# A change to a kernel

A Trainium2 kernel in raw Bass. Each change is traced through the code before it is run; then its result is given, and at the end why.

## The inputs

From the reference program:

~~~python
kernel_name = 'mk_decoder_postln_d1_seqx_r4_3c1b0a'
~~~

The reference program's inputs, by name, type and shape:

~~~text
x: float32 [16, 256, 256]
ctx_1024: float32 [16, 256, 256]
L0_attn_Wq: float32 [256, 256]
L0_attn_bq: float32 [256]
L0_attn_Wk: float32 [256, 256]
L0_attn_bk: float32 [256]
L0_attn_Wv: float32 [256, 256]
L0_attn_bv: float32 [256]
L0_attn_Wo: float32 [256, 256]
L0_attn_bo: float32 [256]
L0_xattn_in_proj_w: float32 [768, 256]
L0_xattn_in_proj_b: float32 [768]
L0_xattn_out_proj_w: float32 [256, 256]
L0_xattn_out_proj_b: float32 [256]
L0_ffn_router_weight: float32 [32, 256]
L0_ffn_router_bias: float32 [32]
L0_ffn_gate_w: float32 [32, 128, 256]
L0_ffn_up_w: float32 [32, 128, 256]
L0_ffn_down_w: float32 [32, 256, 128]
L0_ffn_shared_gate_w: float32 [256, 256]
L0_ffn_shared_up_w: float32 [256, 256]
L0_ffn_shared_down_w: float32 [256, 256]
~~~

## The kernel

This version passes the check below. Parts that the changes do not touch are left out, as marked.

~~~python
import numpy as np
import concourse.bass as bass
from concourse import mybir
from contextlib import ExitStack
P = 128
D = 256
DK = D // P
S = 256
T = S // P
H, HD = 16, 16
CH = 64
NP = H // 2
E, EI = 32, 128
GRP, GE = 4, E // 4
TOPK, TOPG = 4, 2
SH = 256
ROUTE_SCALE = 2.5
LN_EPS = 1e-5
BIG = 1e30
RW = D + 2
UNROLL = 8
ROWS = 16
YS = 4
FT = 2
STEPS = 8
WORD = 6
VW = 2 * 2 * HD
SEMAPHORES = (
    "a_gb", "a_hg", "a_k", "a_pT", "a_pr", "a_prT", "a_q", "a_sc", "a_sh", "a_tanh", "a_v",
    "a_vo", "a_x2T", "a_xbT", "a_yb", "a_z", "g_iota", "g_own", "g_row", "g_rs1", "g_rs2", "g_xc", "g_xc2", "ld_base", "ld_cT",
    "ld_const", "ld_w", "ld_we", "ld_x", "ld_xT", "p_av1", "p_av2", "p_down", "p_gu", "p_hbT", "p_k",
    "p_out2", "p_pT", "p_prT", "p_q", "p_r", "p_rank", "p_router", "p_s1", "p_s2", "p_setup", "p_shin",
    "p_shout", "p_tab", "p_v", "p_vo", "p_x1T", "p_x2T", "p_xbT", "p_z", "st_base", "st_row",
    "v_acc", "v_const", "v_hb", "v_hb1", "v_hbT", "v_hs", "v_idx", "v_key", "v_msel", "v_mx", "v_mxh", "v_nblk", "v_o",
    "v_onehot", "v_own", "v_pT", "v_pre1", "v_pre2", "v_r", "v_rd", "v_rep", "v_row", "v_setup", "v_sh",
    "v_tab", "v_th", "v_ve1", "v_ve2", "v_x1", "v_x1T", "v_x2", "v_zrow", "st_zrow",
    "a_norm", "g_frs", "g_sum", "v_fve", "v_nmr", "v_sum", *(f"{n}{u}" for n in ("ld_f", "st_out") for u in range(STEPS)),
    *(f"ld_row{u}" for u in range(ROWS)), *(f"st_y{u}" for u in range(YS)))
def shapes(nseq):
    n = nseq * S
    blocks = n * TOPK // P + E
    blocks = -(-blocks // UNROLL) * UNROLL
    return n, P + n, blocks
def constants(nseq):
    n, region, blocks = shapes(nseq)
    p = np.arange(P)
    table = blocks + UNROLL
    parts = [
        np.eye(P),
        (p[:, None] < p[None, :]),
        np.ones((P, P)),
        (p[:, None] // HD % 2 == np.arange(2)[None]),
        (p[:, None] // CH == (np.arange(VW) // (2 * HD) + np.arange(VW) // HD)[None] % 2),
        np.tile(np.arange(E) * region + P + 1.0, (P, 1)),
        (p[:, None] <= np.arange(E)[None]),
        np.tile(np.arange(table), (P, 1)),
        p[:, None],
        n * TOPK + np.arange(blocks)[None, :] * P + p[:, None],
    ]
    at, out = 0, {}
    for name, a in zip(("ident", "before", "ones", "headmask", "ownkeys", "region", "upto", "blockno", "part", "nowhere"), parts):
        out[name] = (at, a.shape[1])
        at += a.shape[1]
    return out, np.concatenate([a.astype(np.float32) for a in parts], axis=1)
def build(nc, d, out):
    F32, I32 = mybir.dt.float32, mybir.dt.int32
    ALU, ACT, AX = mybir.AluOpType, mybir.ActivationFunctionType, mybir.AxisListType
    nseq = d["x"].shape[0]
    N, REGION, BLOCKS = shapes(nseq)
    CC, _ = constants(nseq)
    TABLE = BLOCKS + UNROLL
    TILES = N // P
    routed = nc.dram_tensor("routed", (E * REGION, RW), F32).ap()
    y = nc.dram_tensor("y", (TOPK * N + BLOCKS * P, D), F32).ap()
    base = nc.dram_tensor("base", (N, D), F32).ap()
    ctx = ExitStack()
    with ctx:
        def sb(name, shape, dt=F32):
            return ctx.enter_context(nc.sbuf_tensor(f"{name}_tile", shape, dt))
        def sem(name):
            return ctx.enter_context(nc.semaphore(name))
        bank = [ctx.enter_context(nc.psum_tensor(f"bank{b}", [P, 512], F32)) for b in range(8)]
        const = sb("const", [P, sum(w for _, w in CC.values())])
        def c(name, rows=P):
            at, w = CC[name]
            return const[0:rows, at:at + w]
        ident = c("ident")
# ... lines 88 to 108 left out
        upto = sb("upto", [E, 1])
# ... lines 110 to 115 left out
        def sa(name, shape, dt=F32):
            return ctx_a.enter_context(nc.sbuf_tensor(f"{name}_tile", shape, dt))
# ... lines 118 to 132 left out
        prT = sa("prT", [P, T, T, P])
        xc = sa("xc", [P, T, D])
        st1 = sa("st1", [P, T, 6])
        ag1 = sa("ag1", [P, T, 2])
        ve1 = sa("ve1", [P, T])
        rs1 = sa("rs1", [P, T])
        x1 = sa("x1", [P, T, D])
        x1T = sa("x1T", [P, DK, S])
        half_neg = sa("half_neg", [P, T])
        qT = sa("qT", [P, DK, S])
        kM = sa("kM", [P, DK, S // CH, 2, CH])
        vM = sa("vM", [P, T, NP, VW])
        mxh = sa("mxh", [P, 4, T, 2, 2])
        sh = sa("sh", [P, 4, T, 4 * CH])
        pT = sa("pT", [P, T, NP, P])
        rden = sa("rden", [P, DK * S])
        oT = sa("oT", [P, DK, S])
        xc2 = sa("xc2", [P, T, D])
        st2 = sa("st2", [P, T, 6])
        ag2 = sa("ag2", [P, T, 2])
        ve2 = sa("ve2", [P, T])
        rs2 = sa("rs2", [P, T])
        row = sa("row", [P, TOPK, T, RW])
        x2 = sa("x2", [P, T, D])
        x2T = sa("x2T", [P, DK, S])
        hs = sa("hs", [P, DK, S])
        hsT = sa("hsT", [P, DK, S])
        acc_sb = sa("acc_sb", [P, T, D])
        sc = sa("sc", [P, T, E])
        sfc = sa("sfc", [P, T, E])
        g8 = sa("g8", [P, T, GRP, 8])
# ... lines 164 to 202 left out
        SEM = {name: sem(name) for name in SEMAPHORES}
        def after(e, semaphore, value):
            if value > 0:
                e.wait_ge(semaphore, value)
        class Own:
            def __init__(self, e, name):
                self.e, self.name, self.n = e, name, 0
            def __call__(self, ins):
                self.n += 1
                ins.then_inc(SEM[self.name], 1)
                self.e.wait_ge(SEM[self.name], self.n)
        def number(turn, u):
            return turn * UNROLL + u
        def experts(e, turn):
            out = []
            for j in range(2):
                w = e.value_load(words[0:1, bass.ds(turn, 1), j], min_val=0, max_val=E ** WORD - 1)
                out += [w // E ** v % E for v in range(WORD)]
            return out
        blk = ctx.enter_context(nc.Block())
        def turns():
            for t in range(nseq + 3):
                yield [t - part if 0 <= t - part < nseq else None for part in range(4)]
        def transpose(e, o, i):
            return e.transpose(o, i, ident)
# ... lines 228 to 266 left out
        def pe_vo(e, i):
            e.wait_ge(SEM["a_z"], i + 1)
            for t in range(T):
                for k in range(DK):
                    m = e.matmul(bank[0][:, t * D:(t + 1) * D], xT[:, k, t * P:(t + 1) * P], g_vo[:, k, :],
                                 start=k == 0, stop=k == DK - 1)
            m.then_inc(SEM["p_vo"], 1)
        def pe_scores1(e, i):
            e.wait_ge(SEM["a_z"], i + 1)
            e.wait_ge(SEM["v_r"], i + 1)
            for t in range(T):
                for k in range(DK):
                    m = e.matmul(bank[1][:, t * S:(t + 1) * S], zT[:, k, t * P:(t + 1) * P], xT[:, k, :],
                                 start=k == 0, stop=k == DK - 1)
            m.then_inc(SEM["p_s1"], 1)
        def pe_prT(e, i):
            e.wait_ge(SEM["a_pr"], i + 1)
            e.wait_ge(SEM["a_vo"], i + 1)
            for t in range(T):
                for u in range(T):
                    m = transpose(e, bank[0][:, (t * T + u) * P:(t * T + u + 1) * P], pr[:, t, u * P:(u + 1) * P])
            m.then_inc(SEM["p_prT"], 1)
        def pe_av1(e, i):
            e.wait_ge(SEM["a_prT"], i + 1)
            for t in range(T):
                for u in range(T):
                    m = e.matmul(bank[1][:, t * D:(t + 1) * D], prT[:, t, u, :], vo[:, u, :],
                                 start=u == 0, stop=u == T - 1)
            m.then_inc(SEM["p_av1"], 1)
        def pe_x1T(e, i):
            e.wait_ge(SEM["v_x1"], i + 1)
            for k in range(DK):
                for t in range(T):
                    m = transpose(e, bank[0][:, k * S + t * P:k * S + (t + 1) * P], x1[:, t, k * P:(k + 1) * P])
            m.then_inc(SEM["p_x1T"], 1)
        def pe_kv(e, i):
            e.wait_ge(SEM["ld_cT"], 16 * (i + 1))
# ... lines 304 to 310 left out
            for t in range(T):
                for h in range(2):
                    for k in range(DK):
                        m = e.matmul(bank[3 + t][:, h * P:(h + 1) * P],
                                     cT[:, k, t, h:h + 2, :].rearrange("p a c -> p (a c)"),
                                     w_cross[:, k, 2, :].rearrange("p (n h d) -> p n h d", h=2, d=HD)[:, :, h, :],
                                     start=k == 0, stop=k == DK - 1)
            m.then_inc(SEM["p_v"], 1)
        def pe_q(e, i):
            e.wait_ge(SEM["v_x1T"], i + 1)
            after(e, SEM["v_pre2"], i)
            for db in range(DK):
                for k in range(DK):
                    m = e.matmul(bank[5][:, db * S:(db + 1) * S], w_cross[:, k, 0, db * P:(db + 1) * P], x1T[:, k, :],
                                 start=k == 0, stop=k == DK - 1)
            m.then_inc(SEM["p_q"], 1)
        def pe_scores2(e, i):
            e.wait_ge(SEM["a_q"], i + 1)
            e.wait_ge(SEM["a_k"], i + 1)
            e.wait_ge(SEM["a_v"], i + 1)
            for t in range(T):
                for hf in range(DK):
# ... lines 333 to 339 left out
            m.then_inc(SEM["p_s2"], 1)
        def pe_pT(e, i):
            e.wait_ge(SEM["v_sh"], T * (i + 1))
            for t in range(T):
                e.wait_ge(SEM["a_sh"], T * i + t + 1)
                for hf in range(DK):
                    for j in range(4):
                        m = transpose(e, bank[2 + 2 * t + hf][:, j * P:(j + 1) * P], sh[:, j, t, hf * P:(hf + 1) * P])
                    m.then_inc(SEM["p_pT"], 1)
        def pe_av2(e, i):
            for t in range(T):
                e.wait_ge(SEM["a_pT"], 2 * i + t + 1)
                e.wait_ge(SEM["v_pT"], 2 * i + t + 1)
                for g in range(DK):
                    for a in range(2):
                        own = slice(a * 2 * HD, (a + 1) * 2 * HD)
                        at = slice(g * S + t * P + a * CH, g * S + t * P + (a + 1) * CH)
                        for j in range(4):
                            e.matmul(bank[2][32 * j:32 * j + 32, at], vM[:, t, 4 * g + j, own],
                                     pT[:, t, 4 * g + j, a * CH:(a + 1) * CH], start=True, stop=True)
                        for j in range(4):
                            m = e.matmul(bank[3][32 * j:32 * j + 32, at], c("ownkeys")[:, own],
                                         pT[:, t, 4 * g + j, a * CH:(a + 1) * CH], start=True, stop=True)
            m.then_inc(SEM["p_av2"], 1)
        def pe_out2(e, i):
            e.wait_ge(SEM["v_o"], i + 1)
            for t in range(T):
                for k in range(DK):
                    m = e.matmul(bank[5][:, t * D:(t + 1) * D], oT[:, k, t * P:(t + 1) * P], w_cross[:, k, 3, :],
                                 start=k == 0, stop=k == DK - 1)
            m.then_inc(SEM["p_out2"], 1)
        def pe_x2T(e, i):
            e.wait_ge(SEM["v_x2"], i + 1)
            after(e, SEM["v_key"], i)
            for k in range(DK):
                for t in range(T):
                    m = transpose(e, bank[6][:, k * S + t * P:k * S + (t + 1) * P], x2[:, t, k * P:(k + 1) * P])
            m.then_inc(SEM["p_x2T"], 1)
        def pe_router(e, i):
            e.wait_ge(SEM["a_x2T"], i + 1)
            after(e, SEM["v_acc"], i)
            e.wait_ge(SEM["ld_w"], 16 * 3)
            for t in range(T):
                for k in range(DK):
                    m = e.matmul(bank[7][:, t * E:(t + 1) * E], x2T[:, k, t * P:(t + 1) * P], w_router[:, k, :],
                                 start=k == 0, stop=k == DK - 1)
            m.then_inc(SEM["p_router"], 1)
        def pe_shared_in(e, i):
            for h in range(2):
                if h == 1:
                    e.wait_ge(SEM["a_sc"], i + 1)
                for b in range(DK):
                    for k in range(DK):
                        m = e.matmul(bank[6 + h][:, b * S:(b + 1) * S],
                                     w_shared_in[:, k, h * SH + b * P:h * SH + (b + 1) * P], x2T[:, k, :],
                                     start=k == 0, stop=k == DK - 1)
                m.then_inc(SEM["p_shin"], 1)
        def pe_shared_out(e, i):
            e.wait_ge(SEM["v_hs"], i + 1)
            for t in range(T):
                for k in range(DK):
                    m = e.matmul(bank[7][:, t * D:(t + 1) * D], hsT[:, k, t * P:(t + 1) * P], w_shared_out[:, k, :],
                                 start=k == 0, stop=k == DK - 1)
            m.then_inc(SEM["p_shout"], 1)
        def pe_rank(e, i):
            e.wait_ge(SEM["v_msel"], i + 1)
            f = lambda a: a[:, :, :].rearrange("p t x -> p (t x)")
            e.matmul(bank[6][:, 0:T * E], c("before"), f(msel), start=True, stop=False)
            m = e.matmul(bank[6][:, 0:T * E], c("ones"), f(macc), start=False, stop=True)
            m.then_inc(SEM["p_rank"], 1)
        def pe_tables(e):
            e.wait_ge(SEM["v_key"], nseq)
            e.wait_ge(SEM["v_acc"], nseq)
            e.matmul(bank[7][0:E, 0:1], macc[:, 0, :], c("ones")[:, 0:1], start=True, stop=True)\
                .then_inc(SEM["p_tab"], 1)
            e.wait_ge(SEM["v_nblk"], 1)
            e.matmul(bank[7][0:E, 1:2], c("upto", E), nblk[:, :], start=True, stop=True).then_inc(SEM["p_tab"], 1)
            e.wait_ge(SEM["v_onehot"], 1)
            e.matmul(bank[5][0:1, 0:TABLE], counts[:, :], onehot[:, :], start=True, stop=True)
            e.matmul(bank[6][0:1, 0:TABLE], c("ones", E)[:, 0:1], past[:, :], start=True, stop=True)
            e.matmul(bank[6][0:1, TABLE:2 * TABLE], nblk[:, :], past[:, :], start=True, stop=True)\
                .then_inc(SEM["p_tab"], 1)
            e.wait_ge(SEM["v_tab"], 1)
            e.matmul(bank[5][:, 0:BLOCKS], c("ones", 1), tab[:, 3, 0:BLOCKS], start=True, stop=True)\
                .then_inc(SEM["p_tab"], 1)
        def pe_xbT(e, b, u):
            n = number(b, u)
            e.wait_ge(SEM[f"ld_row{n % ROWS}"], 16 * (n // ROWS + 1))
            after(e, SEM["a_xbT"], n - 1)
            for k in range(DK):
                m = transpose(e, bank[u % 2][:, k * P:(k + 1) * P], rowsb[n % ROWS][:, k * P:(k + 1) * P])
            m.then_inc(SEM["p_xbT"], 1)
        def pe_gu(e, b, u, w):
            n = number(b, u)
            e.wait_ge(SEM["a_xbT"], n + 1)
            after(e, SEM["v_hb"], n - 1)
            for k in range(DK):
                m = e.matmul(bank[2 + u % 2][:, 0:2 * EI], xbT[u % 2][:, k * P:(k + 1) * P],
                             w_flat[:, bass.ds(w * 3 * D + k * D, D)], start=k == 0, stop=k == DK - 1)
            m.then_inc(SEM["p_gu"], 1)
        def pe_hbT(e, b, u):
            n = number(b, u)
            e.wait_ge(SEM["v_hb"], n + 1)
            transpose(e, bank[4 + u % 2][:, 0:P], hb[u % 2][:, :]).then_inc(SEM["p_hbT"], 1)
        def pe_down(e, b, u, w):
            n = number(b, u)
            e.wait_ge(SEM["v_hbT"], n + 1)
            after(e, SEM["a_yb"], n - 1)
            e.matmul(bank[6 + u % 2][:, 0:D], hbT[u % 2][:, :], w_flat[:, bass.ds(w * 3 * D + 2 * D, D)],
                     start=True, stop=True).then_inc(SEM["p_down"], 1)
        GROUPS = TILES // FT
        def flat(a):
            return a.rearrange("p t d -> p (t d)")
        def sync_out(e):
            for a in range(YS):
                e.wait_ge(SEM[f"st_y{a}"], 16 * BLOCKS // YS)
            for g in range(GROUPS):
                u = g % STEPS
                after(e, SEM[f"st_out{u}"], 16 * (g // STEPS))
                e.dma_start(f4[u][:, :, :, :],
                            y[0:TOPK * N, :].rearrange("(k p j) d -> p k j d", k=TOPK, p=P)
                            [:, :, g * FT:(g + 1) * FT, :]).then_inc(SEM[f"ld_f{u}"], 16)
# ... lines 462 to 477 left out
            def means(g):
                u, n = g % STEPS, g // STEPS + 1
                e.wait_ge(SEM["g_frs"], g + 1)
                e.scalar_tensor_tensor(fnmr[u][:, :], fag[u][:, :, 0], -1.0, frs[u][:, :], ALU.mult, ALU.mult)\
                    .then_inc(SEM["v_nmr"], 1)
# ... lines 483 to 488 left out
            def sums(g):
                u, n = g % STEPS, g // STEPS + 1
                if g == 0:
                    e.wait_ge(SEM["ld_base"], 16)
                e.wait_ge(SEM[f"ld_f{u}"], 16 * n)
                e.tensor_tensor(flat(f4[u][:, 2, :, :]), flat(f4[u][:, 2, :, :]), flat(f4[u][:, 3, :, :]), ALU.add)\
                    .then_inc(SEM["g_own"], 1)
                e.wait_ge(SEM["g_own"], g + 1)
                e.tensor_tensor(flat(f4[u][:, 2, :, :]), flat(f4[u][:, 2, :, :]),
                                flat(base_sb[:, g * FT:(g + 1) * FT, :]), ALU.add).then_inc(SEM["g_sum"], 1)
            def power(g):
                u, n = g % STEPS, g // STEPS + 1
                e.wait_ge(SEM["v_fve"], g + 1)
                e.tensor_tensor(frs[u][:, :], fve[u][:, :], fhalf[:, :], ALU.pow).then_inc(SEM["g_frs"], 1)
# ... lines 503 to 521 left out
        def _(e):
            pe_setup(e)
            for i0, i1, i2, i3 in turns():
# ... lines 525 to 537 left out
                    pe_scores2(e, i1)
                if i0 is not None:
                    pe_vo(e, i0)
                if i2 is not None:
                    pe_router(e, i2)
                if i0 is not None:
                    pe_prT(e, i0)
                if i1 is not None:
                    pe_pT(e, i1)
                if i0 is not None:
                    pe_av1(e, i0)
                if i1 is not None:
                    pe_av2(e, i1)
                if i2 is not None:
                    pe_shared_in(e, i2)
                if i0 is not None:
                    pe_x1T(e, i0)
                if i1 is not None:
                    pe_out2(e, i1)
                if i2 is not None:
                    pe_shared_out(e, i2)
            pe_tables(e)
            e.wait_ge(SEM["ld_we"], 16 * nseq)
            first = experts(e, 0)
            pe_xbT(e, 0, 0)
            pe_xbT(e, 0, 1)
            pe_gu(e, 0, 0, first[0])
            pe_xbT(e, 0, 2)
            pe_gu(e, 0, 1, first[1])
            pe_xbT(e, 0, 3)
            pe_gu(e, 0, 2, first[2])
            pe_hbT(e, 0, 0)
            for turn in range(BLOCKS // UNROLL):
                b = turn
                w = experts(e, turn)
                for u in range(UNROLL):
# ... lines 574 to 580 left out
                    pe_down(e, b, u, w[u])
        def copy(e, o, i, done):
            e.activation(o, i, ACT.Copy).then_inc(SEM[done], 1)
        def act_z(e, i):
            e.wait_ge(SEM["p_z"], i + 1)
            after(e, SEM["p_s1"], i)
            for k in range(DK):
                m = e.activation(zT[:, k, :], bank[0][:, k * S:(k + 1) * S], ACT.Identity, bias=g_bias[:, k, 0:1])
            m.then_inc(SEM["a_z"], 1)
        def act_kv(e, i):
            e.wait_ge(SEM["p_k"], i + 1)
            after(e, SEM["p_s2"], i)
            for k in range(DK):
                for hh in range(2):
                    places = slice(0, 4, 3) if hh == 0 else slice(1, 3)
                    m = e.activation(
                        kM[:, k, :, :, :].rearrange("p (t a) h c -> p t (a h) c", a=2)[:, :, places, :],
                        bank[2][:, k * S:(k + 1) * S].rearrange("p (t a c) -> p t a c", a=2, c=CH),
                        ACT.Identity, scale=c("headmask")[:, hh:hh + 1], bias=bk_masked[:, k, hh:hh + 1])
            m.then_inc(SEM["a_k"], 1)
            e.wait_ge(SEM["p_v"], i + 1)
            after(e, SEM["p_av2"], i)
            for t in range(T):
                for hh in range(2):
                    for a in range(2):
                        rows = slice((a ^ hh) * CH, ((a ^ hh) + 1) * CH)
                        at = (2 * a + hh) * HD
                        m = e.activation(vM[rows, t, :, at:at + HD],
                                         bank[3 + t][rows, hh * P:(hh + 1) * P].rearrange("p (n d) -> p n d", d=HD),
                                         ACT.Copy)
            m.then_inc(SEM["a_v"], 1)
        def act_vo(e, i):
            e.wait_ge(SEM["p_vo"], i + 1)
            after(e, SEM["p_av1"], i)
            copy(e, vo[:, :, :].rearrange("p t d -> p (t d)"), bank[0][:, :], "a_vo")
        def act_tanh(e, i):
            e.wait_ge(SEM["p_s1"], i + 1)
            after(e, SEM["v_th"], i)
            for t in range(T):
                e.activation(t1[:, t, :], bank[1][:, t * S:(t + 1) * S], ACT.Tanh, scale=0.5, bias=r_half[:, t:t + 1])
                m = e.activation(t2[:, t, :], bank[1][:, t * S:(t + 1) * S], ACT.Tanh, bias=r_sb[:, t:t + 1])
            m.then_inc(SEM["a_tanh"], 1)
        def act_pr(e, i):
            e.wait_ge(SEM["v_mx"], i + 1)
            after(e, SEM["p_prT"], i)
            for t in range(T):
                m = e.activation(pr[:, t, :], th[:, t, :], ACT.Exp, scale=0.1, bias=nmx[:, t:t + 1],
                                 accum_out=den[:, t:t + 1])
            m.then_inc(SEM["a_pr"], 1)
        def act_prT(e, i):
            e.wait_ge(SEM["p_prT"], i + 1)
            after(e, SEM["p_av1"], i)
            copy(e, prT[:, :, :, :].rearrange("p a b c -> p (a b c)"), bank[0][:, :], "a_prT")
        def act_q(e, i):
            e.wait_ge(SEM["p_q"], i + 1)
            after(e, SEM["p_s2"], i)
            for k in range(DK):
                m = e.activation(qT[:, k, :], bank[5][:, k * S:(k + 1) * S], ACT.Identity,
                                 bias=b_cross[:, k, 0:1])
            m.then_inc(SEM["a_q"], 1)
        def act_sh(e, i):
            for t in range(T):
                e.wait_ge(SEM["v_sh"], T * i + t + 1)
                e.activation(sh[:, :, t, :], sh[:, :, t, :], ACT.Exp, scale=HD ** -0.5).then_inc(SEM["a_sh"], 1)
        def act_pT(e, i):
            for t in range(T):
                e.wait_ge(SEM["p_pT"], 4 * i + 2 * t + 1)
                after(e, SEM["p_av2"], i)
                copy(e, pT[:, t, 0:4, :].rearrange("p a b -> p (a b)"), bank[2 + 2 * t][:, :], "a_pT")
        def act_x2T(e, i):
            e.wait_ge(SEM["p_x2T"], i + 1)
            after(e, SEM["p_shin"], T * i)
            copy(e, x2T[:, :, :].rearrange("p a b -> p (a b)"), bank[6][:, :], "a_x2T")
        def act_sc(e, i):
            e.wait_ge(SEM["p_router"], i + 1)
            after(e, SEM["v_msel"], i)
            e.activation(sc[:, :, :].rearrange("p a b -> p (a b)"), bank[7][:, 0:T * E], ACT.Tanh, scale=0.5)\
                .then_inc(SEM["a_sc"], 1)
        def act_gates(e, i):
            e.wait_ge(SEM["p_shin"], 2 * i + 1)
            after(e, SEM["v_hs"], i)
            e.activation(hs[:, :, :].rearrange("p a b -> p (a b)"), bank[6][:, :], ACT.Tanh, scale=0.5)\
                .then_inc(SEM["a_hg"], 1)
        def act_xbT(e, b, u):
            n = number(b, u)
            e.wait_ge(SEM["p_xbT"], n + 1)
            after(e, SEM["p_gu"], n - 1)
            copy(e, xbT[u % 2][:, :], bank[u % 2][:, 0:D], "a_xbT")
        def act_gb(e, b, u):
            n = number(b, u)
            e.wait_ge(SEM["p_gu"], n + 1)
            after(e, SEM["v_hb"], n - 1)
            e.activation(gb[u % 2][:, :], bank[2 + u % 2][:, 0:EI], ACT.Tanh, scale=0.5).then_inc(SEM["a_gb"], 1)
        def act_yb(e, b, u):
            n = number(b, u)
            e.wait_ge(SEM["p_down"], n + 1)
            after(e, SEM[f"st_y{n % YS}"], 16 * (n // YS))
            e.activation(yb[n % YS][:, :], bank[6 + u % 2][:, 0:D], ACT.Copy, scale=rowsb[n % ROWS][:, D:D + 1])\
                .then_inc(SEM["a_yb"], 1)
        @blk.scalar
        def _(e):
            e.wait_ge(SEM["v_setup"], 1)
            for i0, i1, i2, i3 in turns():
                if i1 is not None:
# ... lines 685 to 690 left out
                    act_x2T(e, i2)
                if i0 is not None:
                    act_tanh(e, i0)
                if i0 is not None:
                    act_vo(e, i0)
                if i0 is not None:
                    act_pr(e, i0)
                if i2 is not None:
                    act_sc(e, i2)
                if i1 is not None:
                    act_sh(e, i1)
                if i0 is not None:
                    act_prT(e, i0)
                if i1 is not None:
                    act_pT(e, i1)
                if i2 is not None:
                    act_gates(e, i2)
            e.wait_ge(SEM["v_tab"], 1)
            act_xbT(e, 0, 0)
            act_xbT(e, 0, 1)
            act_gb(e, 0, 0)
            act_xbT(e, 0, 2)
            act_gb(e, 0, 1)
            act_xbT(e, 0, 3)
            act_gb(e, 0, 2)
            for turn in range(BLOCKS // UNROLL):
                b = turn
                for u in range(UNROLL):
                    left = BLOCKS - number(b, u)
                    if left > 4:
                        act_xbT(e, b, u + 4)
# ... lines 722 to 725 left out
        def vec_r(e, i, ch):
            e.wait_ge(SEM["p_r"], i + 1)
            after(e, SEM["a_tanh"], i)
            ch(e.tensor_scalar(r_sb[:, :], bank[1][:, 0:T], c_bqbk[:, 0:1], None, ALU.add))
            e.tensor_scalar(r_half[:, :], r_sb[:, :], 0.5, None, ALU.mult)
            e.tensor_scalar(r_neg[:, :], r_sb[:, :], -1.0, None, ALU.mult).then_inc(SEM["v_r"], 1)
        def vec_th(e, i, ch):
            e.wait_ge(SEM["v_r"], i + 1)
            e.wait_ge(SEM["a_tanh"], i + 1)
            after(e, SEM["a_pr"], i)
            for t in range(T):
# ... lines 737 to 739 left out
            f = lambda a: a[:, :, :].rearrange("p a b -> p (a b)")
            e.scalar_tensor_tensor(f(th), f(t2), 1.5, f(th), ALU.mult, ALU.add).then_inc(SEM["v_th"], 1)
            e.wait_ge(SEM["v_th"], i + 1)
            ch(e.tensor_reduce(mx[:, :], th[:, :, :], AX.X, ALU.max))
            e.tensor_scalar(nmx[:, :], mx[:, :], -0.1, None, ALU.mult).then_inc(SEM["v_mx"], 1)
        def stats(e, ch, stats, aggr, ve, told, src):
            for t in range(T):
                m = e.bn_stats(stats[:, t, :], src[:, t, :])
            ch(m)
            for t in range(T):
                m = e.bn_aggr(aggr[:, t, :], stats[:, t, :])
            ch(m)
            e.tensor_scalar(ve[:, :], aggr[:, :, 1], LN_EPS, None, ALU.add).then_inc(SEM[told], 1)
        def normalize(e, src, aggr, rs, dst, done):
            for t in range(T):
                m = e.tensor_scalar(dst[:, t, :], src[:, t, :], aggr[:, t, 0:1], rs[:, t:t + 1],
                                    ALU.subtract, ALU.mult)
            m.then_inc(SEM[done], 1)
        def vec_x1(e, i, ch):
            e.wait_ge(SEM["p_av1"], i + 1)
            e.wait_ge(SEM["a_pr"], i + 1)
            e.wait_ge(SEM["g_xc"], i + 1)
            e.reciprocal(den[:, :], den[:, :]).then_inc(SEM["v_rd"], 1)
            e.wait_ge(SEM["v_rd"], i + 1)
            for t in range(T):
                m = e.scalar_tensor_tensor(xc[:, t, :], bank[1][:, t * D:(t + 1) * D], den[:, t:t + 1],
                                           xc[:, t, :], ALU.mult, ALU.add)
            m.then_inc(SEM["v_pre1"], 1)
            e.wait_ge(SEM["v_pre1"], i + 1)
            stats(e, ch, st1, ag1, ve1, "v_ve1", xc)
        def vec_norm1(e, i, ch):
            e.wait_ge(SEM["g_rs1"], i + 1)
            after(e, SEM["p_x1T"], i)
            after(e, SEM["g_xc2"], i)
            normalize(e, xc, ag1, rs1, x1, "v_x1")
        def vec_x1T(e, i, ch):
            e.wait_ge(SEM["p_x1T"], i + 1)
            after(e, SEM["p_q"], i)
            e.tensor_copy(x1T[:, :, :].rearrange("p a b -> p (a b)"), bank[0][:, :]).then_inc(SEM["v_x1T"], 1)
        def vec_sh(e, i, ch):
            after(e, SEM["p_pT"], 4 * i)
            e.wait_ge(SEM["p_s2"], i + 1)
            for t in range(T):
                cols = slice(t * 4 * CH, (t + 1) * 4 * CH)
                for j in range(4):
                    m = e.tensor_reduce(mxh[:, j, t, :, :].rearrange("p b c -> p (b c)"),
                                        bank[2 + j][:, cols].rearrange("p (a b) -> p a b", b=CH), AX.X, ALU.max)
                m.then_inc(SEM["v_mxh"], 1)
                e.wait_ge(SEM["v_mxh"], T * i + t + 1)
                for j in range(4):
                    most = mxh[:, j, t, :, :].rearrange("p b (c o) -> p (b c) o", o=1).to_broadcast([P, 4, CH])
                    m = e.tensor_tensor(sh[:, j, t, :].rearrange("p (b c) -> p b c", c=CH),
                                        bank[2 + j][:, cols].rearrange("p (a b) -> p a b", b=CH), most, ALU.subtract)
                m.then_inc(SEM["v_sh"], 1)
        def vec_pT(e, i, ch):
            for t in range(T):
                after(e, SEM["p_pT"], 4 * i + 2 * t + 2)
                after(e, SEM["p_av2"], i)
                e.tensor_copy(pT[:, t, 4:8, :].rearrange("p a b -> p (a b)"), bank[3 + 2 * t][:, :])\
                    .then_inc(SEM["v_pT"], 1)
        def vec_o(e, i, ch):
            e.wait_ge(SEM["p_av2"], i + 1)
            after(e, SEM["p_out2"], i)
            ch(e.reciprocal(rden[:, :], bank[3][:, :]))
            e.tensor_tensor(oT[:, :, :].rearrange("p a b -> p (a b)"), bank[2][:, :], rden[:, :], ALU.mult)\
                .then_inc(SEM["v_o"], 1)
        def vec_x2(e, i, ch):
            e.wait_ge(SEM["p_out2"], i + 1)
            e.wait_ge(SEM["g_xc2"], i + 1)
            f = lambda a: a[:, :, :].rearrange("p a b -> p (a b)")
            e.tensor_tensor(f(xc2), bank[5][:, :], f(xc2), ALU.add).then_inc(SEM["v_pre2"], 1)
            e.wait_ge(SEM["v_pre2"], i + 1)
            stats(e, ch, st2, ag2, ve2, "v_ve2", xc2)
        def vec_norm2(e, i, ch):
            e.wait_ge(SEM["g_rs2"], i + 1)
            after(e, SEM["p_x2T"], i)
            after(e, SEM["g_row"], i)
            after(e, SEM["v_acc"], i)
            normalize(e, xc2, ag2, rs2, x2, "v_x2")
        def vec_route(e, i, ch):
            e.wait_ge(SEM["a_sc"], i + 1)
            ch(e.tensor_scalar(sc[:, :, :], sc[:, :, :], 0.5, 0.5, ALU.mult, ALU.add))
            rb = bias_router[:, :].rearrange("p (a b) -> p a b", a=1).to_broadcast([P, T, E])
# ... lines 823 to 863 left out
        def vec_hs(e, i, ch):
            f = lambda a: a[:, :, :].rearrange("p a b -> p (a b)")
            e.wait_ge(SEM["a_hg"], i + 1)
            ch(e.scalar_tensor_tensor(f(hs), f(hs), 1.0, bank[6][:, :], ALU.add, ALU.mult))
            e.wait_ge(SEM["p_shin"], 2 * i + 2)
            after(e, SEM["p_shout"], i)
            e.tensor_tensor(f(hsT), f(hs), bank[7][:, :], ALU.mult).then_inc(SEM["v_hs"], 1)
        def vec_key(e, i, ch):
            e.wait_ge(SEM["p_rank"], i + 1)
# ... lines 873 to 893 left out
        def vec_acc(e, i, ch):
            e.wait_ge(SEM["p_shout"], i + 1)
            after(e, SEM["st_base"], 16 * i)
            for t in range(T):
                m = e.scalar_tensor_tensor(acc_sb[:, t, :], bank[7][:, t * D:(t + 1) * D], 0.5, x2[:, t, :],
                                           ALU.mult, ALU.add)
            m.then_inc(SEM["v_acc"], 1)
        def vec_tables(e, ch):
# ... lines 902 to 909 left out
            ch(e.tensor_scalar(past[:, :], c("blockno", E), upto[:, 0:1], None, ALU.is_ge))
            e.scalar_tensor_tensor(onehot[:, :], c("blockno", E), start[:, 0:1], past[:, :], ALU.is_ge, ALU.subtract)\
                .then_inc(SEM["v_onehot"], 1)
            e.wait_ge(SEM["p_tab"], 3)
            ch(e.tensor_tensor(tab[:, 0, :], c("blockno", 1), bank[6][0:1, TABLE:2 * TABLE], ALU.subtract))
# ... lines 915 to 930 left out
            e.nop().then_inc(SEM["v_tab"], 1)
            e.wait_ge(SEM["p_tab"], 4)
            ch(e.scalar_tensor_tensor(away[:, :], bank[5][:, 0:BLOCKS], c("part")[:, 0:1], c("nowhere"),
                                      ALU.is_gt, ALU.mult))
        def vec_hb(e, b, u):
            n = number(b, u)
            e.wait_ge(SEM["a_gb"], n + 1)
            e.scalar_tensor_tensor(hb1[u % 2][:, :], gb[u % 2][:, :], 1.0, bank[2 + u % 2][:, 0:EI],
                                   ALU.add, ALU.mult).then_inc(SEM["v_hb1"], 1)
            e.wait_ge(SEM["v_hb1"], n + 1)
            after(e, SEM["p_hbT"], n - 1)
            e.tensor_tensor(hb[u % 2][:, :], hb1[u % 2][:, :], bank[2 + u % 2][:, EI:2 * EI], ALU.mult)\
                .then_inc(SEM["v_hb"], 1)
        def vec_idx(e, n):
            e.wait_ge(SEM[f"ld_row{n % ROWS}"], 16 * (n // ROWS + 1))
            after(e, SEM[f"st_y{n % YS}"], 16 * ((n - ROWS) // YS + 1))
            e.tensor_tensor(idcol[n % ROWS][:, :], rowsb[n % ROWS][:, D + 1:RW].bitcast(I32), away[:, n:n + 1],
                            ALU.max).then_inc(SEM["v_idx"], 1)
        def vec_hbT(e, b, u):
            n = number(b, u)
            e.wait_ge(SEM["p_hbT"], n + 1)
            after(e, SEM["p_down"], n - 1)
            e.tensor_copy(hbT[u % 2][:, :], bank[4 + u % 2][:, 0:EI]).then_inc(SEM["v_hbT"], 1)
        @blk.vector
        def _(e):
# ... lines 956 to 970 left out
                    e.tensor_scalar(bk_masked[:, k, hh:hh + 1], c("headmask")[:, hh:hh + 1], b_cross[:, k, 1:2], None,
                                    ALU.mult)
            for k in range(DK):
                for j, b in enumerate((b_attn[:, k, 0:1], b_attn[:, k, 2:3], b_attn[:, k, 3:4])):
                    m = e.tensor_scalar(rep[:, k, j, :], c("ones"), b, None, ALU.mult)
            m.then_inc(SEM["v_rep"], 1)
            e.wait_ge(SEM["p_setup"], 1)
            e.tensor_copy(g_qk[:, :, :].rearrange("p a b -> p (a b)"), bank[0][:, :])
            e.tensor_copy(g_vo[:, :, :].rearrange("p a b -> p (a b)"), bank[1][:, :])
            e.tensor_copy(g_bias[:, :, :], bank[2][:, 0:4].rearrange("p (j k) -> p k j", j=2))
            e.tensor_copy(c_bqbk[:, :], bank[2][:, 8:9])
            e.tensor_copy(c_out[:, :, :].rearrange("p a b -> p (a b)"), bank[3][:, :]).then_inc(SEM["v_setup"], 1)
            for i0, i1, i2, i3 in turns():
                if i0 is not None:
                    vec_r(e, i0, ch)
                if i3 is not None:
                    vec_key(e, i3, ch)
                if i0 is not None:
                    vec_th(e, i0, ch)
                if i1 is not None:
                    vec_sh(e, i1, ch)
                if i2 is not None:
                    vec_route(e, i2, ch)
                if i1 is not None:
                    vec_pT(e, i1, ch)
                if i0 is not None:
                    vec_x1(e, i0, ch)
                if i1 is not None:
                    vec_o(e, i1, ch)
                if i0 is not None:
                    vec_norm1(e, i0, ch)
                if i2 is not None:
                    vec_hs(e, i2, ch)
                if i2 is not None:
                    vec_choice(e, i2, ch)
                if i0 is not None:
                    vec_x1T(e, i0, ch)
                if i1 is not None:
                    vec_x2(e, i1, ch)
                if i2 is not None:
                    vec_acc(e, i2, ch)
                if i1 is not None:
                    vec_norm2(e, i1, ch)
            vec_tables(e, ch)
            e.wait_ge(SEM["v_tab"], 1)
            for n in range(2):
                vec_idx(e, n)
# ... lines 1018 to 1030 left out
        def pool_xc(e, i):
            e.wait_ge(SEM["ld_x"], 16 * (i + 1))
            after(e, SEM["v_x1"], i)
            for t in range(T):
                m = e.tensor_tensor(xc[:, t, :], x_sb[:, t, :], c_out[:, 0, :], ALU.add)
            m.then_inc(SEM["g_xc"], 1)
        def pool_rs1(e, i):
            e.wait_ge(SEM["v_ve1"], i + 1)
            e.tensor_tensor(rs1[:, :], ve1[:, :], half_neg[:, :], ALU.pow).then_inc(SEM["g_rs1"], 1)
        def pool_rs2(e, i):
            e.wait_ge(SEM["v_ve2"], i + 1)
            e.tensor_tensor(rs2[:, :], ve2[:, :], half_neg[:, :], ALU.pow).then_inc(SEM["g_rs2"], 1)
        def pool_row(e, i):
            e.wait_ge(SEM["v_x2"], i + 1)
            after(e, SEM["st_row"], 16 * TOPK * T * i)
            for k in range(TOPK):
                m = e.tensor_copy(row[:, k, :, 0:D], x2[:, :, :])
            m.then_inc(SEM["g_row"], 1)
        def pool_xc2(e, i):
            e.wait_ge(SEM["v_x1"], i + 1)
            after(e, SEM["v_x2"], i)
            for t in range(T):
                m = e.tensor_tensor(xc2[:, t, :], x1[:, t, :], c_out[:, 1, :], ALU.add)
            m.then_inc(SEM["g_xc2"], 1)
        def pool_scatter(e, i):
            e.wait_ge(SEM["v_key"], i + 1)
            e.wait_ge(SEM["v_row"], i + 1)
            for t in range(T):
                for k in range(TOPK):
                    e.indirect_dma_start(routed, bass.IndirectOffsetOnAxis(ap=idx[:, t, k:k + 1], axis=0),
                                         row[:, k, t, :], None).then_inc(SEM["st_row"], 16)
        @blk.gpsimd
        def _(e):
            e.iota(dest_id[:, :, :], [[N, TOPK], [1, T]], base=-T, channel_multiplier=TILES).then_inc(SEM["g_iota"], 1)
            e.wait_ge(SEM["v_setup"], 1)
            e.wait_ge(SEM["v_const"], 1)
            for i0, i1, i2, i3 in turns():
# ... lines 1068 to 1094 left out
            def load_x(e, i):
                after(e, SEM["p_vo"], i)
                after(e, SEM["p_s1"], i)
                after(e, SEM["p_r"], i)
                e.dma_start(xT[:, :, :], d["xT"][bass.ds(i, 1), :, :].rearrange("a p (k s) -> p (a k) s", k=DK))\
                    .then_inc(SEM["ld_xT"], 16)
                after(e, SEM["g_xc"], i)
                e.dma_start(x_sb[:, :, :], d["x"][bass.ds(i, 1), :, :].rearrange("a (t p) d -> p (a t) d", p=P))\
                    .then_inc(SEM["ld_x"], 16)
            def load_c(e, i):
                after(e, SEM["p_v"], i)
                e.dma_start(cT[:, :, :, :, :].rearrange("p k t a s -> p (k t a s)"),
                            d["ctxT"][bass.ds(i, 1), :, :].rearrange("a p s -> p (a s)"))\
                    .then_inc(SEM["ld_cT"], 16)
            def store_acc(e, i):
                e.wait_ge(SEM["v_acc"], i + 1)
                e.dma_start(base.rearrange("(p j) d -> p j d", p=P)[:, i * T:(i + 1) * T, :], acc_sb[:, :, :])\
                    .then_inc(SEM["st_base"], 16)
            def load_rest(e, i):
                if i == 0:
                    e.wait_ge(SEM["v_zrow"], 1)
                    e.dma_start(routed.rearrange("(e r) w -> r e w", e=E)[0:P, :, :],
                                zrow[:, :].rearrange("p (e w) -> p e w", e=1).to_broadcast([P, E, RW]))\
                        .then_inc(SEM["st_zrow"], 16)
                share = E // nseq * 3 * D
                e.dma_start(w_flat[:, bass.ds(i * share, share)],
                            d["w_expert"].rearrange("p e n -> p (e n)")[:, bass.ds(i * share, share)])\
                    .then_inc(SEM["ld_we"], 16)
# ... lines 1123 to 1147 left out
_SHARED = ("w_attn", "b_attn", "b_cross", "bo_rows", "w_cross", "bias_router", "w_router", "w_shared_in",
           "w_shared_out", "w_expert")
def layouts(i):
# ... lines 1151 to 1157 left out
    return {
# ... lines 1159 to 1169 left out
        "bias_router": np.tile(f("L0_ffn_router_bias"), (P, 1)),
# ... lines 1171 to 1176 left out
def kernel(**inputs):
    import concourse.bacc as bacc
    from concourse.bass_utils import run_bass_kernel_spmd
    nc = bacc.Bacc("TRN2", target_bir_lowering=False, num_devices=1)
    arrays = {name: np.ascontiguousarray(a) for name, a in layouts(inputs).items()}
    d = {name: nc.dram_tensor(name, a.shape, mybir.dt.from_np(a.dtype), kind="ExternalInput").ap()
         for name, a in arrays.items()}
    shape = arrays["x"].shape
    out = nc.dram_tensor("out", (shape[0] * S, D), mybir.dt.float32, kind="ExternalOutput").ap()
    build(nc, d, out)
    r = run_bass_kernel_spmd(nc, [arrays], core_ids=[0])
    return r.results[0]["out"].reshape(shape)
~~~

## The check

Each version is built for the chip and then run in the instruction-level simulator with its race detector on. The run must end, and the outputs must be finite and agree with the reference within bounds. A version can fail by a data race, a semaphore race, a deadlock, NaN or inf, wrong values, a read of memory that it has not written, or a refusal by the build. The simulator fills memory that was never written with NaN and refuses most reads of bytes that still belong to an earlier tile.

## Change 1, to the kernel above

~~~diff
--- before.py
+++ after.py
@@ -26,13 +26,13 @@
 WORD = 6
 VW = 2 * 2 * HD
 SEMAPHORES = (
-    "a_gb", "a_hg", "a_k", "a_pT", "a_pr", "a_prT", "a_q", "a_sc", "a_sh", "a_tanh", "a_v",
+    "a_gb", "a_hg", "a_k", "a_num", "a_pT", "a_pr", "a_prT", "a_q", "a_sc", "a_sh", "a_tanh", "a_v",
     "a_vo", "a_x2T", "a_xbT", "a_yb", "a_z", "g_iota", "g_own", "g_row", "g_rs1", "g_rs2", "g_xc", "g_xc2", "ld_base", "ld_cT",
     "ld_const", "ld_w", "ld_we", "ld_x", "ld_xT", "p_av1", "p_av2", "p_down", "p_gu", "p_hbT", "p_k",
     "p_out2", "p_pT", "p_prT", "p_q", "p_r", "p_rank", "p_router", "p_s1", "p_s2", "p_setup", "p_shin",
-    "p_shout", "p_tab", "p_v", "p_vo", "p_x1T", "p_x2T", "p_xbT", "p_z", "st_base", "st_row",
+    "p_shout", "p_spread", "p_tab", "p_v", "p_vo", "p_x1T", "p_x2T", "p_xbT", "p_z", "st_base", "st_row",
     "v_acc", "v_const", "v_hb", "v_hb1", "v_hbT", "v_hs", "v_idx", "v_key", "v_msel", "v_mx", "v_mxh", "v_nblk", "v_o",
-    "v_onehot", "v_own", "v_pT", "v_pre1", "v_pre2", "v_r", "v_rd", "v_rep", "v_row", "v_setup", "v_sh",
+    "v_onehot", "v_own", "v_pT", "v_pre1", "v_pre2", "v_r", "v_rd", "v_rd2", "v_rep", "v_row", "v_setup", "v_sh",
     "v_tab", "v_th", "v_ve1", "v_ve2", "v_x1", "v_x1T", "v_x2", "v_zrow", "st_zrow",
     "a_norm", "g_frs", "g_sum", "v_fve", "v_nmr", "v_sum", *(f"{n}{u}" for n in ("ld_f", "st_out") for u in range(STEPS)),
     *(f"ld_row{u}" for u in range(ROWS)), *(f"st_y{u}" for u in range(YS)))
@@ -50,7 +50,9 @@
         (p[:, None] < p[None, :]),
         np.ones((P, P)),
         (p[:, None] // HD % 2 == np.arange(2)[None]),
-        (p[:, None] // CH == (np.arange(VW) // (2 * HD) + np.arange(VW) // HD)[None] % 2),
+        np.concatenate([((np.arange(62)[None] - 30) % 16 // 2 == 0) & (np.arange(62)[None] >= 30) &
+                        (p[:, None] // CH == (a + np.arange(62)[None]) % 2) for a in range(2)], axis=1),
+        np.concatenate([p[:, None] == 32 * q + np.arange(D)[None] // HD for q in range(4)], axis=1),
         np.tile(np.arange(E) * region + P + 1.0, (P, 1)),
         (p[:, None] <= np.arange(E)[None]),
         np.tile(np.arange(table), (P, 1)),
@@ -58,7 +60,7 @@
         n * TOPK + np.arange(blocks)[None, :] * P + p[:, None],
     ]
     at, out = 0, {}
-    for name, a in zip(("ident", "before", "ones", "headmask", "ownkeys", "region", "upto", "blockno", "part", "nowhere"), parts):
+    for name, a in zip(("ident", "before", "ones", "headmask", "denmask", "spread", "region", "upto", "blockno", "part", "nowhere"), parts):
         out[name] = (at, a.shape[1])
         at += a.shape[1]
     return out, np.concatenate([a.astype(np.float32) for a in parts], axis=1)
@@ -145,7 +147,8 @@
         mxh = sa("mxh", [P, 4, T, 2, 2])
         sh = sa("sh", [P, 4, T, 4 * CH])
         pT = sa("pT", [P, T, NP, P])
-        rden = sa("rden", [P, DK * S])
+        rden = sa("rden", [P, CH])
+        num = sa("num", [P, DK * S])
         oT = sa("oT", [P, DK, S])
         xc2 = sa("xc2", [P, T, D])
         st2 = sa("st2", [P, T, 6])
@@ -352,15 +355,29 @@
                 e.wait_ge(SEM["v_pT"], 2 * i + t + 1)
                 for g in range(DK):
                     for a in range(2):
-                        own = slice(a * 2 * HD, (a + 1) * 2 * HD)
                         at = slice(g * S + t * P + a * CH, g * S + t * P + (a + 1) * CH)
                         for j in range(4):
-                            e.matmul(bank[2][32 * j:32 * j + 32, at], vM[:, t, 4 * g + j, own],
+                            e.matmul(bank[2][32 * j:32 * j + 32, at], vM[:, t, 4 * g + j, a * 2 * HD:(a + 1) * 2 * HD],
                                      pT[:, t, 4 * g + j, a * CH:(a + 1) * CH], start=True, stop=True)
+            for n in range(NP):
+                for t in range(T):
+                    for a in range(2):
+                        group = 32 * (2 * t + a)
+                        m = e.matmul(bank[3][group:group + 32, 0:CH],
+                                     c("denmask")[:, 62 * a + 30 - 2 * n:62 * a + 62 - 2 * n],
+                                     pT[:, t, n, a * CH:(a + 1) * CH], start=n == 0, stop=n == NP - 1)
+            m.then_inc(SEM["p_av2"], 1)
+        def pe_spread(e, i):
+            e.wait_ge(SEM["v_rd2"], i + 1)
+            for t in range(T):
+                for a in range(2):
+                    for g in range(DK):
+                        at = slice(g * S + t * P + a * CH, g * S + t * P + (a + 1) * CH)
                         for j in range(4):
-                            m = e.matmul(bank[3][32 * j:32 * j + 32, at], c("ownkeys")[:, own],
-                                         pT[:, t, 4 * g + j, a * CH:(a + 1) * CH], start=True, stop=True)
-            m.then_inc(SEM["p_av2"], 1)
+                            dims = (2 * t + a) * D + g * P + 32 * j
+                            m = e.matmul(bank[4][32 * j:32 * j + 32, at], c("spread")[:, dims:dims + 32], rden[:, :],
+                                         start=True, stop=True)
+            m.then_inc(SEM["p_spread"], 1)
         def pe_out2(e, i):
             e.wait_ge(SEM["v_o"], i + 1)
             for t in range(T):
@@ -550,6 +567,8 @@
                     pe_av2(e, i1)
                 if i2 is not None:
                     pe_shared_in(e, i2)
+                if i1 is not None:
+                    pe_spread(e, i1)
                 if i0 is not None:
                     pe_x1T(e, i0)
                 if i1 is not None:
@@ -647,6 +666,10 @@
                 e.wait_ge(SEM["p_pT"], 4 * i + 2 * t + 1)
                 after(e, SEM["p_av2"], i)
                 copy(e, pT[:, t, 0:4, :].rearrange("p a b -> p (a b)"), bank[2 + 2 * t][:, :], "a_pT")
+        def act_num(e, i):
+            e.wait_ge(SEM["p_av2"], i + 1)
+            after(e, SEM["v_o"], i)
+            copy(e, num[:, :], bank[2][:, :], "a_num")
         def act_x2T(e, i):
             e.wait_ge(SEM["p_x2T"], i + 1)
             after(e, SEM["p_shin"], T * i)
@@ -703,6 +726,8 @@
                     act_prT(e, i0)
                 if i1 is not None:
                     act_pT(e, i1)
+                if i1 is not None:
+                    act_num(e, i1)
                 if i2 is not None:
                     act_gates(e, i2)
             e.wait_ge(SEM["v_tab"], 1)
@@ -797,11 +822,15 @@
                 after(e, SEM["p_av2"], i)
                 e.tensor_copy(pT[:, t, 4:8, :].rearrange("p a b -> p (a b)"), bank[3 + 2 * t][:, :])\
                     .then_inc(SEM["v_pT"], 1)
+        def vec_rden(e, i, ch):
+            e.wait_ge(SEM["p_av2"], i + 1)
+            after(e, SEM["p_spread"], i)
+            e.reciprocal(rden[:, :], bank[3][:, 0:CH]).then_inc(SEM["v_rd2"], 1)
         def vec_o(e, i, ch):
-            e.wait_ge(SEM["p_av2"], i + 1)
+            e.wait_ge(SEM["p_spread"], i + 1)
+            e.wait_ge(SEM["a_num"], i + 1)
             after(e, SEM["p_out2"], i)
-            ch(e.reciprocal(rden[:, :], bank[3][:, :]))
-            e.tensor_tensor(oT[:, :, :].rearrange("p a b -> p (a b)"), bank[2][:, :], rden[:, :], ALU.mult)\
+            e.tensor_tensor(oT[:, :, :].rearrange("p a b -> p (a b)"), bank[4][:, :], num[:, :], ALU.mult)\
                 .then_inc(SEM["v_o"], 1)
         def vec_x2(e, i, ch):
             e.wait_ge(SEM["p_out2"], i + 1)
@@ -996,9 +1025,11 @@
                 if i0 is not None:
                     vec_x1(e, i0, ch)
                 if i1 is not None:
+                    vec_rden(e, i1, ch)
+                if i0 is not None:
+                    vec_norm1(e, i0, ch)
+                if i1 is not None:
                     vec_o(e, i1, ch)
-                if i0 is not None:
-                    vec_norm1(e, i0, ch)
                 if i2 is not None:
                     vec_hs(e, i2, ch)
                 if i2 is not None:
~~~

### Trace

1. The hunks in order.
- SEMAPHORES gains `a_num`, `p_spread`, `v_rd2`.
- `ownkeys` (64 columns) is replaced by `denmask` (2×62 columns) and `spread` (4×256 columns); `const` grows by 1084 columns, 4336 bytes a partition.
- `rden` shrinks to `[P, CH]`; `num` `[P, 512]` is new.
- `pe_av2`: denominators now accumulate over n in `bank[3][group:group+32, 0:64]`. New `pe_spread` writes `bank[4]`.
- PE order: `pe_spread` after `pe_shared_in`.
- `act_num` copies `bank[2]` to `num`, between `act_pT` and `act_gates`.
- `vec_rden` takes the reciprocal of `bank[3][:, 0:CH]`; `vec_o` multiplies `bank[4]` by `num`.
- Vector order: `vec_rden`, `vec_norm1`, `vec_o`.

2. `denmask` windows. For half a, n = 0 takes local columns 30..61, n = 7 takes 16..47, so all lie inside 0..61. A column c is live when c ≥ 30 and (c−30) % 16 is 0 or 1: c = 30, 31, 46, 47. Output row m corresponds to c = m+30−2n, so the live rows are m = 2n, 2n+1, 16+2n, 17+2n. Over n = 0..7 each of rows 0..31 is live exactly once. For n = 7 these are 14, 15, 30, 31.

3. Key mask. Row m = 2n+hh has c of parity hh, so the mask is `p // CH == (a+hh) % 2`. The old `ownkeys` column index j = 32a+16hh+d gave (a + 2a + hh) % 2 = (a+hh) % 2. The two are the same, and `act_kv` writes `vM` on rows `(a ^ hh) * CH` to match. Row m < 16 of group 2t+a holds the denominator of head m, and rows 16..31 duplicate it.

4. Can inf or NaN enter the spread matmul through 0 × inf? `rden` is the moving operand over all 128 partitions. Groups 0, 32, 64, 96 cover every partition, and each row is a sum of 64 exps (step 2). `vec_sh` subtracts the maximum of each CH block, so the sums are positive. The duplicate rows keep the reciprocal finite everywhere, and `vec_rden` writes all of `rden` before `v_rd2`.

5. Four accumulation groups are open together in `bank[3]`, with n outermost. At n = 0 four `start=True` matmuls land on quadrants 0, 1, 2, 3; n = 1..7 accumulate. The Trainium skill, "PSUM — Partial Sum Buffer", states that a first matmul clears the bits over the bank only on the quadrants it writes, and that groups in different quadrants of one bank are independent. Each output is 32 partitions starting at a multiple of 32, so no group clears another. The groups are column tiles with K = 128, which may share a bank.

6. `spread` index. `dims = (2t+a)*256 + 128g + 32j`; the last value is 768+128+96 = 992, ending at 1024, in range. Column m selects partition 32(2t+a) + 8g + 2j + m//16, which is head 2(4g+j)+hh. The numerator in `bank[2][32j + 16hh + d]` uses `vM` and `pT` of pair 4g+j. The `at` slice is the same expression in both. Over (t, a, g, j) the 64-column slices cover 0..511 on all quadrants, so `vec_o` reads no stale column of `bank[4]`.

7. Waits in the new n loop. It reads `pT[:, t, n]` for both t after the t loop has waited `a_pT` and `v_pT` ≥ 2i+2. It writes `bank[3]`, last read by `vec_pT` t = 0, which the `v_pT` wait covers. `p_av2` still rides on the last matmul, and the Trainium skill, "TensorE: Matmul & The Clock Gate", states that matmuls start and end in program order, so the `bank[2]` writes are complete too.

8. `bank[4]` written by `pe_spread(i)`. Its last reader is `act_pT` t = 1 (`bank[2 + 2 * t]`), which raises `a_pT` to 2i+2. `pe_av2(i)` waited for that earlier on the PE queue. `vec_sh(i)` reads are covered by the `v_sh` wait in `pe_pT`. `vec_o(i−1)` is covered by `pe_out2(i−1)` waiting `v_o` ≥ i, earlier on PE.

9. `bank[4]` after `vec_o(i)`. The next writers are `pe_kv(i+1)` (`bank[3 + t]`), `pe_scores2(i+1)` and `pe_pT(i+1)`. `pe_scores2` stands in the next turn, after `pe_out2(i)` with `e.wait_ge(SEM["v_o"], i + 1)`. The place of `pe_kv` in the turn is left out (lines 525 to 537); that range is the head of the next turn, since the printed tail of the turn does not call it. It therefore follows `pe_out2(i)` as well.

10. `bank[2]` read by `act_num(i)`: it waits `p_av2` ≥ i+1. The next PE write follows `pe_out2(i)` ← `v_o` ← `vec_o` waiting `a_num` ≥ i+1, which closes it. The `bank[3]` read by `vec_rden(i)` is ordered through `v_rd2` → `pe_spread` → later PE work. Scalar reads bank 2 while Vector reads bank 3, so the banks differ. The Vector engine no longer touches bank 2 at this stage.

11. SBUF reuse. For `num`: `after(v_o, i)` guards the overwrite and `a_num` the read; for i = 0 the wait is skipped, and for i = 1 it needs `v_o` ≥ 1. For `rden`: `after(p_spread, i)` guards it. `oT` keeps `after(p_out2, i)`. The removed `ch(reciprocal)` guarded a same-engine read of `rden` that no longer exists; `Own` counts itself, so its numbering adjusts. Each new semaphore gains 1 per sequence from one source.

12. Deadlock in a full turn. PE: av1(i0), av2(i1), shared_in(i2), spread(i1), x1T(i0), out2(i1), shared_out(i2).
- `pe_shared_in` needs `a_sc`, which comes before `act_pT` on Scalar.
- `pe_spread` needs `vec_rden`, which follows `vec_x1` (needs `p_av1`, `a_pr`, `g_xc`) and needs `p_av2`. All are earlier.
- `vec_norm1(i0)` needs `g_rs1` ≥ i0+1 from `pool_rs1` ← `v_ve1`. It now precedes `vec_o`, so it waits on less. Its `p_x1T` and `g_xc2` waits are from the previous turn.
- `pe_x1T` needs `v_x1` from `vec_norm1`, which comes before `vec_o`; `vec_o` needs `p_spread` and `a_num`, both available.
- `act_num` needs `p_av2` and the previous `v_o`. `act_gates` is delayed behind it, and `vec_hs`, its consumer, follows `vec_o`.
The first turn has only i0; in turn nseq the chain runs with i0 absent, and no new wait names it. The GpSimd order is left out and unchanged. No cycle appears.

13. Legality and neighbours. `vec_o` has one PSUM input and one SBUF input, both from partition 0, all fp32. The stationary slices start at 4-byte multiples with 32 columns. `vec_rden` sits between `stats` of `vec_x1` and `normalize` and shares no buffer with them. `act_num` shares no SBUF buffer with `act_pT` or `act_gates`.

14. Space. The growth is 4336 + 2048 + 256 − 2048 = 4592 bytes a partition. `w_flat` accounts for 32×768×4 = 98304 bytes; the other allocations are left out, so the total cannot be formed. The load of `const` is also left out; the tile takes its width from `CC`. Three more semaphores stay below the 256 on the core, of which some are reserved.

15. Weighing. No printed line yields a fault. The riskiest new access is the interleaved accumulation in `bank[3]`, closed by `group = 32 * (2 * t + a)` giving each group its own quadrant. Next is the reuse of `bank[4]`, closed by the `a_pT` wait in `pe_av2` and the `v_o` wait in `pe_out2`. The residual risks are SBUF space and the handling of four open groups in one bank. The forecast is a pass.

Verdict before the run: it passes the check (chance of passing: 80 in 100).

### Result

The version passed the check. It also gave the right result on a Trainium2 chip.

## Why change 1 passed

A near version failed with a data race:

~~~text
PsumBankConflict: PSUM bank conflict (core 0): PE WRITE(bank4) and the earlier PE WRITE(bank4) both use PSUM bank 4, partitions 0-31, and nothing orders them: the earlier instruction is PE instruction #205 and engine PE is only synchronized with PE instructions through #204. PSUM collision: two Tensor Engine matmuls from different row tiles (stationary operands at SBUF partitions 0 and 32, tiling mode 32x128) write the same PSUM bank quadrant (partitions 0-127 and 0-127) without ordering. The PE array runs different row tiles of one tiling mode concurrently; on trn2 this is NRT error 1004 (PSUM_COLLISION) at 4 or more fp32 columns per matmul and silently wrong sums at 1-2 columns.
[cut]
~~~

From that version to this one:

~~~diff
--- before.py
+++ after.py
@@ -53,5 +53,5 @@
         np.concatenate([((np.arange(62)[None] - 30) % 16 // 2 == 0) & (np.arange(62)[None] >= 30) &
                         (p[:, None] // CH == (a + np.arange(62)[None]) % 2) for a in range(2)], axis=1),
-        np.concatenate([p[:, None] % 32 == 8 * g + p[None] // HD for g in range(DK)], axis=1),
+        np.concatenate([p[:, None] == 32 * q + np.arange(D)[None] // HD for q in range(4)], axis=1),
         np.tile(np.arange(E) * region + P + 1.0, (P, 1)),
         (p[:, None] <= np.arange(E)[None]),
@@ -370,11 +370,12 @@
         def pe_spread(e, i):
             e.wait_ge(SEM["v_rd2"], i + 1)
-            for g in range(DK):
-                for t in range(T):
-                    for a in range(2):
-                        group = slice(32 * (2 * t + a), 32 * (2 * t + a) + 32)
+            for t in range(T):
+                for a in range(2):
+                    for g in range(DK):
                         at = slice(g * S + t * P + a * CH, g * S + t * P + (a + 1) * CH)
-                        m = e.matmul(bank[4][:, at], c("spread")[group, g * P:(g + 1) * P], rden[group, :],
-                                     start=True, stop=True)
+                        for j in range(4):
+                            dims = (2 * t + a) * D + g * P + 32 * j
+                            m = e.matmul(bank[4][32 * j:32 * j + 32, at], c("spread")[:, dims:dims + 32], rden[:, :],
+                                         start=True, stop=True)
             m.then_inc(SEM["p_spread"], 1)
         def pe_out2(e, i):
~~~

The fragile place is `pe_spread`: back-to-back matmuls into `bank[4]` with no wait between them. The Trainium skill, "PSUM — Partial Sum Buffer", states that column tiles may share a bank on disjoint partitions, while different row tiles may not use one bank at once.

The near version read `c("spread")[group, ...]` and `rden[group, :]`, 32-partition slices starting at 0, 32, 64, 96. Those are four row tiles, each writing all 128 partitions of `bank[4][:, at]`. The message names stationary operands at partitions 0 and 32, likely a = 0 and a = 1 at g = 0, t = 0. Their columns differ, but the rule goes by bank and quadrant; message and skill page agree.

This version contracts over all 128 partitions: `c("spread")[:, dims:dims + 32], rden[:, :]`. Every matmul has the same row position, and `bank[4][32 * j:32 * j + 32, at]` makes them column tiles. The group choice moved into the constant, `p[:, None] == 32 * q + np.arange(D)[None] // HD`.

That contraction multiplies the other 127 rows of `rden` by zero, so all must be finite. `denmask` ensures it by filling rows 16..31 of each group with copies of rows 0..15.

The trace in hindsight. Steps 4 to 6 rightly settled the values: finite `rden`, one quadrant per group, matching `spread` indices. The row-tile rule was applied only to `bank[3]` (step 5); for `bank[4]` the full-partition operand was noted in step 4 for finiteness, never tested against collision. Step 9 rested on the left-out place of `pe_kv`, step 12 on the left-out GpSimd order, step 14 on left-out allocations and the `const` load; steps 3 and 4 rested on `act_kv` and `vec_sh`, which are printed in full. The pass settles SBUF space, the acceptance of four open groups in `bank[3]`, and those left-out orders; the chip run confirms the values.

To carry over. For new back-to-back matmuls into one PSUM bank, check the start partition and height of the SBUF operands: slices from different row tiles of one tiling mode writing one bank quadrant without ordering collide even on disjoint columns. Where a 0/1 mask over all 128 partitions does the selecting instead, check that every masked row is written and finite.
